# A change to a kernel

A Trainium2 kernel in raw Bass. Each change is traced through the code before it is run; then its result is given, and at the end why.

## The inputs

From the reference program:

~~~python
kernel_name = 'mk_xattn_ffn_d2_seqx_r4_875f87'
~~~

The reference program's inputs, by name, type and shape:

~~~text
x: float32 [8, 256, 256]
ctx_1024: float32 [8, 256, 256]
mask_BxSxS2_bf0: bool [8, 256, 256]
L0_xattn_Wq: float32 [256, 256]
L0_xattn_Wk: float32 [256, 256]
L0_xattn_Wv: float32 [256, 256]
L0_xattn_Wout: float32 [256, 256]
L0_xattn_b_out: float32 [256]
L0_ffn_Wg: float32 [256, 16]
L0_ffn_bg: float32 [16]
L0_ffn_bias: float32 [16]
L0_ffn_W1: float32 [16, 256, 512]
L0_ffn_b1: float32 [16, 512]
L0_ffn_W2: float32 [16, 512, 256]
L0_ffn_b2: float32 [16, 256]
L1_xattn_Wq: float32 [256, 256]
L1_xattn_bq: float32 [256]
L1_xattn_Wk: float32 [256, 256]
L1_xattn_bk: float32 [256]
L1_xattn_Wv: float32 [256, 256]
L1_xattn_bv: float32 [256]
L1_xattn_Wo: float32 [256, 256]
L1_xattn_bo: float32 [256]
L1_ffn_ln_g: float32 [256]
L1_ffn_ln_b: float32 [256]
L1_ffn_Wr: float32 [256, 7]
L1_ffn_W1: float32 [7, 256, 1024]
L1_ffn_W3: float32 [7, 256, 1024]
L1_ffn_W2: float32 [7, 1024, 256]
L1_ffn_W1s: float32 [256, 1024]
L1_ffn_W3s: float32 [256, 1024]
L1_ffn_W2s: float32 [1024, 256]
~~~

## The kernel

This version passes the check below. Parts that the changes do not touch are left out, as marked.

~~~python
from contextlib import ExitStack, contextmanager
import numpy as np
import concourse.bass as bass
from concourse import mybir
F32 = mybir.dt.float32
F32R = mybir.dt.float32r
BF16 = mybir.dt.bfloat16
I32 = mybir.dt.int32
U32 = mybir.dt.uint32
U8 = mybir.dt.uint8
ALU = mybir.AluOpType
ACT = mybir.ActivationFunctionType
AX = mybir.AxisListType
P = 128
B, S, D = 8, 256, 256
T = B * S
NT = T // P
TPB = S // P
DC = D // P
H = 16
DK = D // H
# ... lines 22 to 24 left out
STACK_Q = (0, 0, 0, 1, 1, 2)
STACK_K = (0, 1, 2, 0, 1, 0)
KS = len(STACK_Q) * DK
G = 4
KT = KS + 2 * G
NG = H // G
ROWS = P // G
# ... lines 32 to 58 left out
def alloc(nc, ctx):
    def sb(name, shape, dt=F32):
        return ctx.enter_context(nc.sbuf_tensor(name, shape, dt))
# ... lines 62 to 68 left out
    m["before"] = sb("before", [P, P], BF16)
    m["minus"] = sb("minus", [P, G, S], BF16)
# ... lines 71 to 90 left out
def load_stack(eng, stack, j, parts_dram, w, n, loaded, only=range(PARTS)):
# ... lines 92 to 98 left out
def free(u):
    return u + 1
def ready(u, n=0):
    return u + 1 + n
def attend_block(nc, m, a, layer, W, parts_dram, vals, fill, ctxT, x=None, masks=None, ye=None, constants=False, ahead=None, router=None):
    causal = masks is not None
    KINDS = (1, 0)
    biased = "bq" in W
    ctx = ExitStack()
    with ctx:
        def sb(name, shape, dt=F32):
            return ctx.enter_context(nc.sbuf_tensor(f"{name}_{layer}", shape, dt))
        signal = ctx.enter_context(signals(nc, m["resting"]))
        def sem(name):
            return signal(f"{name}_{layer}")
        pool_stepped, pool_splits = sem("pool_stepped"), [0]
        measured = sem("measured")
        def sems(name, n=2):
            return [sem(f"{name}{j}") for j in range(n)]
        RING = 2
        if ahead is None:
            wk, wv, wq, wo = (sb(n, [P, DC, D]) for n in ("wk", "wv", "wq", "wo"))
            bo = sb("bo", [P, D])
            cst = sb("cst", [P, 2, DC, S])
        else:
            wk, wv, wq, wo, bo, bias, bvb, cst = (ahead[n] for n in ("wk", "wv", "wq", "wo", "bo", "bias", "bvb", "cst"))
# ... lines 125 to 130 stand in the diff
        share = sb("share", [P, 2, TPB, G])
        on = sb("on", [P, 2, TPB, H, DK])
        oT = sb("oT", [P, DC, S])
        stats = sb("stats", [P, TPB, 6])
        mv = sb("mv", [P, TPB, 2])
        row_stats = sb("row_stats", [P, NT + 2 * TPB, 6])
        mean_var = sb("mean_var", [P, NT + 2 * TPB, 2])
        spread = sb("spread", [P, NT])
        bits = sb("bits", [P, NT])
        near = sb("near", [P, NT])
        rstd = sb("rstd", [P, NT])
        offset = sb("offset", [P, NT])
        warm = sb("warm", [P, 1])
        h = sb("h", [P, 2, TPB, D])
        hT = sb("hT", [P, 2, DC, S])
        full = sb("full", [P, 2, len(KINDS), DC, S])
        rest = sb("rest", [P, len(KINDS), DC, S])
        parts = sb("cut", [P, 2, len(KINDS), PARTS, DC, S], BF16)
        if ye is not None:
# ... lines 150 to 156 left out
        ps = ctx.enter_context(nc.psum_tensor(f"att_ps_{layer}", [P, 8, 512], F32))
        SB, TB, OB, MB, XB = 0, 2, 4, 6, 7
# ... lines 159 to 175 left out
        top_ready, top_turned, row_ready = sem("top_ready"), sem("top_turned"), sem("row_ready")
        scoredT, exped, valued, o_ready = sem("scoredT"), sem("exped"), sem("valued"), sem("o_ready")
# ... lines 178 to 181 left out
        AHEAD = 2 * H
# ... lines 183 to 188 left out
        UNITS = [(0, 0, 4), (1, 0, 2), (1, 2, 2)] if causal else [(t, x, 2) for t in range(TPB) for x in (0, 2)]
        NU = len(UNITS)
# ... lines 191 to 195 left out
        def after(at):
            n, j, r, g = at
            return (n, j, r, g + 1) if g + 1 < NG else (n + 1, 1 - j, r + j, 0)
        def prior(at):
            n, j, r, g = at
            return (n, j, r, g - 1) if g else (n - 1, 1 - j, None, NG - 1)
        def group(at):
            return at[0] * NG + at[3]
        def unit_bank(at, u):
            return SB + (at[3] * NU + u) % RING
        def fed(n):
            return not isinstance(n, int) or n + FEED < B
        def normed_ahead(n):
            return not isinstance(n, int) or n + NORM < B
        def batches(eng, batch):
            batch(0, 0, 0, True, False)
            with eng.Fori(0, (B - NORM - 1) // 2) as i:
                batch(2 * i + 1, 1, i, False, False)
                batch(2 * i + 2, 0, i + 1, False, False)
            for n in range(B - NORM, B):
                batch(n, n % 2, n // 2, False, n == B - 1)
        def by_query(at):
            return ps[:, OB + at[3] % 2, S:2 * S].rearrange("p (t x r) -> p t x r", t=TPB, x=G)
        def early(f):
# ... lines 220 to 227 stand in the diff
            return fed(n)
        def xres_tile(n, t):
            return m["xres"][:, bass.ds(n * TPB + t, 1), :].rearrange("p a d -> p (a d)")
        def split(eng, f, w):
            j, at = f % 2, KINDS.index(w)
            whole, r, pt = full[:, j, at], rest[:, at], parts[:, j, at]
            eng.wait_ge(taken[w], f + 1)
            if f >= 2:
                eng.wait_ge(parts_stored[j], 16 * len(KINDS) * (f // 2))
            first = eng.tensor_copy(pt[:, 0], whole)
            eng.drain()
            eng.tensor_tensor(r, whole, pt[:, 0], ALU.subtract)
            eng.drain()
            second = eng.tensor_copy(pt[:, 1], r)
            eng.drain()
            third = eng.tensor_tensor(pt[:, 2], r, pt[:, 1], ALU.subtract)
            if f == 0 and w == 0:
                first.then_inc(piece_ready, 1)
                second.then_inc(piece_ready, 1)
            third.then_inc(parts_ready[w], 1)
# ... lines 248 to 274 left out
        def root(eng, f, n):
            def of(ap, lo=f * TPB):
                return ap[:, lo:lo + n * TPB]
# ... lines 278 to 301 left out
        def _(sp):
# ... lines 303 to 336 left out
            def first_queries():
# ... lines 338 to 341 left out
                for part in range(PARTS):
                    sp.wait_ge(pieces_stored[part], 16)
                    load_stack(sp, qs, 0, parts_dram, 0, 0, stacks_loaded[0], (part,))
# ... lines 345 to 358 left out
            for f in range(FEED, B):
# ... lines 360 to 362 left out
                sp.wait_ge(scoredT, (f + 1) * H)
# ... lines 364 to 372 left out
        def _(pool):
# ... lines 374 to 385 left out
            def values(n):
                pool.wait_ge(v_taken, n + 1)
                if n >= 2:
                    pool.wait_ge(valued, (n - 1) * NG + 2)
                for t in range(TPB):
                    to = v[:, n % 2, t, :, 0:DK]
                    if biased:
                        last = pool.tensor_tensor(to, vals[:, n * TPB + t], bvb[:].rearrange("p (h d) -> p h d", h=H), ALU.add)
# ... lines 394 to 396 left out
            def join_bias(f):
                pool.wait_ge(h_ready, f + 1)
                xt = m["xres"][:, f * TPB:(f + 1) * TPB]
                pool.tensor_tensor(xt, xt, bo[:].unsqueeze(1).to_broadcast([P, TPB, D]), ALU.add).then_inc(bo_joined, 1)
# ... lines 401 to 403 left out
            if constants:
# ... lines 405 to 409 left out
                for part in range(2):
                    pool.drain()
                    last = pool.affine_select(out=m["minus"][:], in_=m["minus"][:], compare_op=ALU.not_equal, fill=-1.0,
                                              base=-(KS + part * G), pattern=[[-1, G], [0, S]], channel_multiplier=1)
# ... lines 414 to 452 left out
            for n in range(B):
# ... lines 454 to 461 left out
                if fed(n):
                    if ye is not None:
                        split_stepwise(pool, f, 1)
                    else:
                        split(pool, f, 1)
# ... lines 467 to 470 left out
                if fed(n):
                    split(pool, f, 0)
# ... lines 473 to 481 left out
        def _(dve):
# ... lines 483 to 495 left out
            def reduce(at, u):
                qt, x0, heads = UNITS[u]
                dve.wait_ge(scored, ready(group(at) * NU + u))
                src = ps[:, unit_bank(at, u), :].rearrange("p (h k) -> p h k", h=heads)[:, :, 0:keys(qt)]
                dve.tensor_reduce(tops_at(at[3])[:, qt, x0:x0 + heads], src, AX.X, ALU.max).then_inc(reduced, 1)
            def tops(at):
                g = at[3]
                tp, pt = tops_at(g), top_parts[:, g % 2]
                floor = FLOOR if causal else -3e38
                dve.drain()
                dve.tensor_scalar(pt[:, :, 0], tp, floor, None, ALU.max)
                dve.drain()
                dve.scalar_tensor_tensor(out=pt[:, :, 1], in0=tp, scalar=floor, in1=pt[:, :, 0], op0=ALU.max, op1=ALU.subtract).then_inc(top_ready, 1)
            def normalize(at):
                n, j, r, g = at
                dve.wait_ge(o_turned, ready(group(at)))
# ... lines 512 to 519 left out
                dve.tensor_tensor(on[:, j, :, g * G:(g + 1) * G, :], by_query(at)[:, :, :, 0:DK],
                                  dst.unsqueeze(3).to_broadcast([P, TPB, G, DK]), ALU.mult).then_inc(normed, 1)
            def residual(n):
                dve.wait_ge(bo_joined, n + 1)
                dve.wait_ge(out_made, n + 1)
                xt = m["xres"][:, bass.ds(n * TPB, TPB), :]
                dve.tensor_tensor(xt, xt, ps[:, XB, :].rearrange("p (t d) -> p t d", t=TPB), ALU.add).then_inc(out_taken, 1)
            def statistics(n, t):
                dve.bn_stats(stats[:, t, :], xres_tile(n, t))
            def aggregate(n):
                dve.drain()
                for t in range(TPB):
                    dve.bn_aggr(mv[:, t, :], stats[:, t, :])
                dve.drain()
                moved = dve.tensor_copy(m["mv"][:, bass.ds(n * TPB, TPB), :], mv[:])
                if isinstance(n, int) and n == B - 2:
                    moved.then_inc(measured, 1)
            def set_keys(j):
                for g in range(NG):
                    last = dve.tensor_copy(ks[KS:KT, j, g * G:(g + 1) * G, :], m["minus"][KS:KT])
                last.then_inc(keys_set, 1)
            def batch(n, j, r, first, last):
                f = n + NORM
# ... lines 543 to 555 stand in the diff
                                dve.drain()
                            combine(f, t, c)
                        if g == 1 and gathered and u < TPB:
                            if u == 0:
                                dve.drain()
                            moments(f, u, (1 - j,))
                        if g in (0, 1) and first and ye is None:
                            if g == 0 and u == 0:
                                dve.wait_ge(x_loaded[2], 16)
                            for i in range(2 * (g * NU + u), min(2 * (g * NU + u + 1), (B - NORM) * TPB)):
                                moments(NORM + i // TPB, i % TPB)
                        if g == 3 and u == 0 and not first:
                            residual(n - 1)
                            dve.drain()
# ... lines 570 to 576 stand in the diff
                        set_keys(1)
                    if g == 1 and gathered:
                        dve.drain()
                        averages(f, (1 - j,)).then_inc(spread_ready, 1)
                    if g == 1 and first and ye is None:
                        dve.drain()
                        for i in range(NORM, B):
                            closing = averages(i)
                        closing.then_inc(spread_ready, 1)
                    if g == 3 and not first:
                        aggregate(n - 1)
            def prepare(f, n, k):
                for i in range(f, f + n):
                    if ye is not None:
                        rows_back(dve, i)
                        for c in range(2):
                            if c:
                                dve.drain()
                            for t in range(TPB):
# ... lines 596 to 612 left out
            if ye is not None:
                dve.memset(v[:], 1.0).then_inc(v_cleared, 1)
                set_keys(0)
                set_keys(1)
                split(dve, 0, 1)
                prepare(0, 1, 1)
                split(dve, 1, 1)
                split(dve, 0, 0)
                prepare(1, 1, 2)
                prepare(NORM - 1, 1, 3)
            else:
                prepare(0, 1, 1)
                split(dve, 0, 1)
                prepare(1, NORM - 1, 2)
                split(dve, 0, 0)
                if constants:
                    dve.wait_ge(minus_ready, 1)
                set_keys(0)
                if causal:
# ... lines 632 to 642 stand in the diff
            dve.drain()
            for t in range(TPB):
                statistics(B - 1, t)
            aggregate(B - 1)
        @block.scalar
        def _(act):
            lead(act, exped, RING)
            def norm_rows(f, j, t):
                if t == 0:
                    if ye is not None:
                        act.wait_ge(root_ready, f + 1)
                    elif isinstance(f, int):
                        act.wait_ge(root_ready, (1, 2, 2, 3)[min(f, NORM)])
                    else:
                        act.wait_ge(root_ready, 3)
                    if not (isinstance(f, int) and f < 2):
                        act.wait_ge(h_turned, f - 1)
                i = bass.ds(f * TPB + t, 1)
                last = act.activation(h[:, j, t, :], xres_tile(f, t), ACT.Identity, scale=rstd[:, i], bias=offset[:, i])
                if t == TPB - 1:
                    last.then_inc(h_ready, 1)
            def take_turned(f, j):
# ... lines 665 to 667 left out
                act.activation(hT[:, j].rearrange("p c s -> p (c s)"), ps[:, place(f, OB), :], ACT.Copy).then_inc(hT_ready, 1)
            def take_whole(f, j, w):
                bank, to = place(f, (TB, SB)[w]), full[:, j, KINDS.index(w)]
# ... lines 671 to 676 left out
                else:
                    last = act.activation(to.rearrange("p c s -> p (c s)"), ps[:, bank, :], ACT.Copy)
                last.then_inc(taken[w], 1)
            def take_values(f):
                act.wait_ge(v_made, f + 1)
                act.activation(vals[:, bass.ds(f * TPB, TPB), :, :],
                               ps[:, place(f, OB), :].rearrange("p (t h d) -> p t h d", t=TPB, h=H), ACT.Copy).then_inc(v_taken, 1)
            def take(at):
                g = at[3]
                act.wait_ge(valued, ready(group(at), 2))
                act.wait_ge(normed, free(group(at)))
                act.activation(o[:, g % 2], ps[:, OB + g % 2, 0:S], ACT.Copy).then_inc(o_ready, 1)
            def take_all(n):
                act.wait_ge(all_turned, n + 1)
                act.activation(oT[:].rearrange("p c s -> p (c s)"), ps[:, XB, :], ACT.Copy).then_inc(all_taken, 1)
            def take_unit(n, j, slot):
                kind, f = TAKEN.get(slot), n + FEED
                if kind is None or not comes(n, kind):
                    return
                if kind == "k":
                    take_whole(f, j, 1)
                elif kind == "rows":
                    take_turned(f, j)
                elif kind == "q":
                    take_whole(f, j, 0)
                elif kind == "v":
                    take_values(f)
                elif kind == "all":
                    take_all(n - 1)
# ... lines 706 to 716 stand in the diff
                        take_unit(n, j, slot)
                        act.wait_ge(scoredT, ready(n * H + slot, AHEAD))
# ... lines 719 to 724 stand in the diff
                act.activation(rstd[:, some], spread[:, some], ACT.Sqrt).then_inc(root_made, 1)
            if ye is not None:
                act.wait_ge(ahead["loaded"], ahead["count"])
                act.activation(warm[:], m["ident"][:, 0:1], ACT.Sqrt)
                for f in range(FEED):
                    take_whole(f, f, 1)
                    take_values(f)
            square_root(0, 1, 1)
            for f in range(FEED):
                if ye is None and f:
                    take_whole(f, f, 1)
                for t in range(TPB):
                    norm_rows(f, f, t)
                if ye is None and f == 0:
                    take_whole(f, f, 1)
                take_turned(f, f)
                if f and ye is not None:
                    square_root(NORM - 1, 1, 3)
                    act.activation(warm[:], offset[:, 0:1], ACT.Exp)
                take_whole(f, f, 0)
                if f == 0:
                    square_root(1, 1 if ye is not None else NORM - 1, 2)
                if ye is None:
# ... lines 748 to 753 stand in the diff
        @block.tensor
        def _(pe):
            lead(pe, valued, 2)
            lead(pe, scoredT, AHEAD)
            def turn_rows(f, j):
                pe.wait_ge(h_ready, f + 1)
                for t in range(TPB):
                    for c in range(DC):
                        last = pe.transpose(ps[:, place(f, OB), c * S + t * P:c * S + (t + 1) * P], h[:, j, t, c * P:(c + 1) * P], m["ident"][:])
                last.then_inc(h_turned, 1)
            def make_queries(f, j, dh):
                if dh == 0:
                    pe.wait_ge(hT_ready, f + 1)
                for c in range(DC):
                    last = pe.matmul(ps[:, place(f, TB), dh * S:(dh + 1) * S], wq[:, c, dh * P:(dh + 1) * P], hT[:, j, c, :],
                                     start=c == 0, stop=c == DC - 1)
                if dh == DC - 1:
                    last.then_inc(made[0], 1)
# ... lines 772 to 783 left out
                if t == TPB - 1:
                    last.then_inc(v_made, 1)
            def score(at, u):
                n, j, r, g = at
                qt, x0, heads = UNITS[u]
                if g == 0 and u == 0:
                    pe.wait_ge(stacks_loaded[j], 16 * len(STACK_Q) * 2 * (r + 1))
                    if causal:
                        pe.wait_ge(shut_ready, n + 1)
                pe.wait_ge(reduced, free(group(at) * NU + u))
                for x1 in range(heads):
                    hd = g * G + x0 + x1
                    out = ps[:, unit_bank(at, u), x1 * 512 // heads:x1 * 512 // heads + keys(qt)]
                    last = pe.matmul(out, qs[0:KS, j, hd, qt * P:(qt + 1) * P], ks[0:KS, j, hd, 0:keys(qt)], start=True, stop=not causal)
                    if causal:
                        last = pe.matmul(out, m["identb"][:], closed(n, 0, qt, 0, keys(qt)), start=False, stop=True)
                last.then_inc(scored, 1)
            def closed(n, w, t, lo, hi):
                return shut[:, w, bass.ds(n, 1), t, lo:hi].rearrange("p a k -> p (a k)")
# ... lines 803 to 811 stand in the diff
                n, j, r, g = at
                hd = g * G + x0
                if x0 == 0:
                    pe.wait_ge(row_ready, ready(group(at)))
                if x0 == 0 and g == 0:
                    pe.wait_ge(keys_set, 1 if ye is None and isinstance(n, int) and n == 0 else 2)
                pe.wait_ge(exped, free(n * H + hd))
                col = 0
                for kt in range(TPB):
                    q0 = first_q(kt)
                    out = ps[:, TB + x0 % RING, col:col + S - q0]
                    col += S - q0
                    last = pe.matmul(out, ks[:, j, hd, kt * P:(kt + 1) * P], qs[:, j, hd, q0:S], start=True, stop=not causal)
                    if causal:
                        last = pe.matmul(out, m["identb"][:], closed(n, 1, kt, q0, S), start=False, stop=True)
                last.then_inc(scoredT, 1)
            def value(at):
                n, j, r, g = at
                if g == 0:
                    pe.wait_ge(v_ready, n + 1)
                pe.wait_ge(normed, free(group(at)))
                pe.wait_ge(exped, ready(n * H + g * G + G - 1, RING))
                for kt in range(TPB):
                    q0 = first_q(kt)
                    for x0 in range(G):
                        last = pe.matmul(ps[x0 * ROWS:(x0 + 1) * ROWS, OB + g % 2, q0:S], v[:, j, kt, g * G + x0, :],
                                         probs[:, g % 2, x0, kt * S:kt * S + S - q0], start=kt == 0, stop=kt == TPB - 1,
                                         tile_position=(0, x0 * ROWS))
                last.then_inc(valued, 1)
            def turn_o(at):
                g = at[3]
                pe.wait_ge(o_ready, ready(group(at)))
# ... lines 844 to 846 left out
            def turn_all(n, j):
                pe.wait_ge(normed, ready(n * NG + NG - 1, 2))
# ... lines 849 to 860 left out
            def feed(n, j, r, slot):
                if slot not in SLOTS or not comes(n, SLOTS[slot][0]):
                    return
                kind, half = SLOTS[slot]
                f = n + FEED
                first = isinstance(n, int) and n == 0
                if kind == "k":
                    if half == 0:
                        pe.wait_ge(v_taken, f)
                    make_keys(f, j, r + 1, half)
                elif kind == "rows":
                    pe.wait_ge(taken[1], f + 1)
                    turn_rows(f, j)
                elif kind == "all":
                    if fed(n):
                        pe.wait_ge(hT_ready, f + 1)
                    else:
                        pe.wait_ge(out_taken, n)
                        pe.wait_ge(v_taken, B)
                    turn_all(n - 1, 1 - j)
                elif kind == "q":
                    if half == 0 and not first:
                        pe.wait_ge(all_taken, n)
                    make_queries(f, j, half)
                elif kind == "out":
                    if half == 0 and fed(n):
                        pe.wait_ge(taken[0], f + 1)
                    project(n - 1, half)
                elif kind == "v":
                    if half == 0 and first:
                        pe.wait_ge(taken[0], f + 1)
                    elif half == 0:
                        pe.wait_ge(out_taken, n + 1)
                    make_values(f, j, half)
# ... lines 895 to 924 stand in the diff
            if ahead is None:
                pe.wait_ge(wk_loaded, 16)
            else:
                pe.wait_ge(ahead["loaded"], ahead["count"])
            if ye is not None:
                for f in range(FEED):
                    for c in range(DC):
                        make_keys(f, f, 0, c)
                    for t in range(TPB):
                        make_values(f, f, t)
            for f in range(FEED):
                if ye is None:
                    for c in range(DC):
                        make_keys(f, f, 0, c)
                else:
                    pe.wait_ge(v_taken, f + 1)
                turn_rows(f, f)
                if f and ye is not None:
                    pe.wait_ge(taken[1], FEED)
                    for u in range(RING):
                        score((0, 0, 0, 0), u)
                if f == 0 and ahead is None:
                    pe.wait_ge(wq_loaded, 16)
                for c in range(DC):
                    make_queries(f, f, c)
                if ye is None:
                    if f == 0:
                        pe.wait_ge(wv_loaded, 16)
                    for t in range(TPB):
                        make_values(f, f, t)
            if ye is None:
                for w in KINDS:
                    pe.wait_ge(taken[w], FEED)
            pe.wait_ge(v_taken, FEED)
            if constants:
# ... lines 960 to 965 stand in the diff
            turn_o(ended)
            pe.wait_ge(out_taken, B)
            turn_all(B - 1, 1)
            for t in range(TPB):
                project(B - 1, t)
def route_block(nc, m, layer, E, a, hall, router, shared=None, biases=None, rows=None, W=None, ctxT=None, ahead=None):
    ctx = ExitStack()
    with ctx:
        def sb(name, shape, dt=F32):
            return ctx.enter_context(nc.sbuf_tensor(f"{name}_r{layer}", shape, dt))
        signal = ctx.enter_context(signals(nc, m["resting"]))
        def sem(name):
            return signal(f"{name}_r{layer}")
        def sems(name, n=2):
            return [sem(f"{name}{j}") for j in range(n)]
        capped = layer == 1
        N2 = 2 * NT
        wr, w_loaded = router["wr"], router["loaded"]
        bias = lng = router["table"]
# ... lines 985 to 1014 left out
        ps = ctx.enter_context(nc.psum_tensor(f"route_ps_{layer}", [P, 8, 512], F32))
        TB, LB, RB, CB, WB = 0, 2, 4, 5, 6
        QUARTERS = 1 if capped else 4
        BQ, TQ = B // QUARTERS, NT // QUARTERS
# ... lines 1019 to 1069 left out
        def _(act):
            act.wait_ge(var_ready, 1)
            act.activation(m["rstd"][:, LAST_ROWS], m["rstd"][:, LAST_ROWS], ACT.Sqrt).then_inc(root_ready, 1)
            def take_across(n):
                act.wait_ge(across_made, n + 1)
                act.activation(across[:, n], ps[0:E, WB + n % 2, 0:S], ACT.Copy).then_inc(across_ready, 1)
            for n in range(B):
# ... lines 1077 to 1080 left out
                act.activation(hT[:, j].rearrange("p c s -> p (c s)"), ps[:, TB + j, :], ACT.Copy).then_inc(hT_ready[j], 1)
# ... lines 1082 to 1087 left out
        def _(pe):
            pe.wait_ge(w_loaded, loads)
            def turn(n):
# ... lines 1091 to 1094 left out
                for t in range(TPB):
                    for c in range(DC):
                        last = pe.transpose(ps[:, TB + j, c * S + t * P:c * S + (t + 1) * P], hall[:, n * TPB + t, c * P:(c + 1) * P], m["ident"][:])
                last.then_inc(turned[j], 1)
            ranks = ps[:, RB, 0:N2 * E].rearrange("p (c t e) -> p c t e", c=2, t=NT)
            def rank(q):
                pe.wait_ge(picked, q + 1)
                lo, hi = q * TQ, (q + 1) * TQ
                pe.matmul(ranks[:, :, lo:hi], m["before"][:], pick[:, :, lo:hi], start=q == 0, stop=False, skip_group_check=True)
                for t in range(lo, min(hi, NT - 1)):
                    n = NT - 1 - t
                    pe.matmul(ranks[:, :, t + 1:NT], m["ones"][:], pick[:, :, t].unsqueeze(2).to_broadcast([P, 2, n, E]),
# ... lines 1107 to 1145 left out
            pe.matmul(ranks[:, 1], m["ones"][:], firsts[:].unsqueeze(1).to_broadcast([P, NT, E]),
                      start=False, stop=True, skip_group_check=True).then_inc(ranks_made, 1)
        @block.vector
        def _(dve):
# ... lines 1150 to 1154 left out
            def norm(n):
# ... lines 1156 to 1163 left out
                if capped:
                    dve.drain()
                    dve.tensor_tensor(hn[:, n], hn[:, n], lng[:, 0].unsqueeze(1).to_broadcast([P, TPB, D]), ALU.mult)
                    dve.drain()
                    last = dve.tensor_tensor(hall[:, n * TPB:(n + 1) * TPB], hn[:, n], lng[:, 1].unsqueeze(1).to_broadcast([P, TPB, D]), ALU.add)
# ... lines 1169 to 1171 left out
            def pick_two(q):
                tiles = slice(q * TQ, (q + 1) * TQ)
                def over_tiles(ap):
                    return ap.unsqueeze(1).to_broadcast([P, TQ, E])
                def over_experts(ap):
                    return ap.unsqueeze(2).to_broadcast([P, TQ, E])
# ... lines 1178 to 1211 left out
            def over_all(ap):
                return ap.unsqueeze(1).to_broadcast([P, N2, E])
# ... lines 1214 to 1220 left out
            else:
                dve.wait_ge(totals_made, 1)
                then(dve.tensor_reduce(load[:], ps[:, CB, 0:TQ * E].rearrange("p (t e) -> p e t", t=TQ), AX.X, ALU.add))
                then(dve.tensor_tensor(full[:], load[:].unsqueeze(2).to_broadcast([P, E, NT]), steps[:].unsqueeze(1).to_broadcast([P, E, NT]), ALU.is_gt))
                then(dve.tensor_reduce(nblk[:], full[:], AX.X, ALU.add))
                then(dve.tensor_tensor(cum[:], nblk[:].unsqueeze(1).to_broadcast([P, E, E]), upto[:], ALU.mult))
# ... lines 1227 to 1247 left out
            else:
# ... lines 1249 to 1253 left out
                then(dve.tensor_tensor(past[:], last_blk[:].unsqueeze(1).to_broadcast([P, NB0, E]), blocks[:].unsqueeze(2).to_broadcast([P, NB0, E]), ALU.is_le))
# ... lines 1255 to 1257 left out
def experts0_block(nc, m, a, rows, ye, b1, b2, b_loaded):
    ctx = ExitStack()
    with ctx:
        def sb(name, shape, dt=F32):
            return ctx.enter_context(nc.sbuf_tensor(f"{name}_e0", shape, dt))
# ... lines 1263 to 1281 left out
        ps = ctx.enter_context(nc.psum_tensor("e0_ps", [P, 8, 512], F32))
        XB, HB, YB, OB = 0, 2, 4, 6
# ... lines 1284 to 1301 left out
        def _(sp):
            def load(i, j):
                n = RING * i + j
                e = sp.value_load(m["block_expert"][0:1, bass.ds(n, 1)], min_val=0, max_val=E0 - 1)
                sp.wait_ge(y_made, free(n))
# ... lines 1307 to 1313 left out
        def _(pool):
            pool.wait_ge(owners_ready, 1)
            for n in range(NB0):
                pool.wait_ge(turned, free(n))
                pool.indirect_dma_start(x[:, n % RING], None, rows, bass.IndirectOffsetOnAxis(ap=owner[:, n:n + 1], axis=0)).then_inc(x_loaded[n % RING], 16)
        @block.scalar
        def _(act):
# ... lines 1321 to 1326 left out
            def hide(i, j):
                n = RING * i + j
                e = act.value_load(m["block_expert"][0:1, bass.ds(n, 1)], min_val=0, max_val=E0 - 1)
                act.wait_ge(hid_made, ready(n, MADE))
                act.wait_ge(y_made, free(n) + Y_MADE - 2)
# ... lines 1332 to 1335 left out
            def store(i, j):
                n = RING * i + j
                act.wait_ge(y_ready, ready(n, 2))
# ... lines 1339 to 1352 left out
        def _(dve):
# ... lines 1354 to 1366 left out
            for k in range(0, 2 * NT, MARKS):
                some, t = slice(k, k + MARKS), k % NT
                dve.tensor_tensor(in_block[:, some], m["count"][:, 0:NB0].unsqueeze(1).to_broadcast([P, MARKS, NB0]),
                                  blk[:, some].unsqueeze(2).to_broadcast([P, MARKS, NB0]), ALU.is_equal).then_inc(blocks_marked, 1)
                dve.tensor_tensor(in_lane[:, some], m["count"][:].unsqueeze(1).to_broadcast([P, MARKS, P]),
                                  lane[:, some].unsqueeze(2).to_broadcast([P, MARKS, P]), ALU.is_equal)
                dve.drain()
                dve.tensor_tensor(tokens[:, some, 1], in_block[:, some],
                                  m["tile_of"][:, t:t + MARKS].unsqueeze(2).to_broadcast([P, MARKS, NB0]), ALU.mult).then_inc(tiles_ready, 1)
# ... lines 1376 to 1381 left out
            def take_rows(i, j):
                n = RING * i + j
                dve.wait_ge(turned, ready(n, TURNED))
                dve.wait_ge(hid_made, free(n))
                dve.tensor_copy(xT[:, j % 2].rearrange("p c s -> p (c s)"), ps[:, XB + j % 2, 0:DC * P]).then_inc(xT_ready, 1)
            def take_sums(i, j):
                n = RING * i + j
                e = dve.value_load(m["block_expert"][0:1, bass.ds(n, 1)], min_val=0, max_val=E0 - 1)
                dve.wait_ge(y_made, ready(n, Y_MADE))
# ... lines 1391 to 1404 left out
        def _(pe):
# ... lines 1406 to 1408 left out
            def turn(i, j):
                n = RING * i + j
                pe.wait_ge(x_loaded[j], 16 * (i + 1))
                pe.wait_ge(xT_ready, free(n))
# ... lines 1413 to 1415 left out
            def first(i, j):
                n = RING * i + j
                pe.wait_ge(w_loaded[j], 16 * (i + 1))
                pe.wait_ge(xT_ready, ready(n, 2))
                pe.wait_ge(hid_ready, free(n))
# ... lines 1421 to 1424 left out
            def second(i, j):
                n = RING * i + j
                pe.wait_ge(hid_ready, ready(n, 2))
                pe.wait_ge(y_ready, free(n))
# ... lines 1429 to 1431 left out
            def round_of(i, known):
                for j in range(min(known, RING)):
                    if j + 1 < known:
                        first(*at(i, j + 1))
# ... lines 1436 to 1447 left out
            first(0, 0)
# ... lines 1449 to 1451 left out
def experts1_block(nc, m, a, hall, xe, ye, out, sw, sw_loaded):
    ctx = ExitStack()
    with ctx:
        def sb(name, shape, dt=F32):
            return ctx.enter_context(nc.sbuf_tensor(f"{name}_e1", shape, dt))
# ... lines 1457 to 1474 left out
        ps = ctx.enter_context(nc.psum_tensor("e1_ps", [P, 8, 512], F32))
        AB, BB, YB, XB = 0, 2, 4, 7
# ... lines 1477 to 1528 left out
        def _(sp):
            def load(v, c, row):
                sp.wait_ge(w_cut, free(routed(v, c)))
# ... lines 1532 to 1586 left out
        def _(act):
            primed(act, y_taken[0])
            def shared_high(c):
                act.activation(swp[:, c, 0], sw[:, c], ACT.Copy).then_inc(sw_high, 1)
            def weights_high(v, c):
                act.wait_ge(w_loaded[c % 2], 16 * ((v - FIRST) * (FC1 // 2) + c // 2 + 1))
                act.wait_ge(second_done, (v * FC1 + c) * 2 + 2)
                act.activation(wp[:, c % 2, 0], w[:, c % 2], ACT.Copy).then_inc(w_high, 1)
            act.wait_ge(sw_loaded, 16)
            shared_high(0)
            def rows_high(lot, half):
                act.wait_ge(x_staged, ready(lot.round0 + staged_by(lot, half), 1))
                act.activation(xT[:, 0, :, halves(lot, half)], staged[:, :, halves(lot, half)], ACT.Copy).then_inc(x_high, 1)
            def take_y(lot, bank):
                act.wait_ge(second_done, ready(lot.v * UN + UN - 2 + bank, 4))
                last = act.activation(y[:, 2 * bank:2 * bank + 2].rearrange("p n d -> p (n d)"), ps[:, YB + bank], ACT.Copy)
# ... lines 1603 to 1606 left out
            def body(lot, row, following, previous):
                v = lot.v
                for u in range(UN):
                    k, n = v * UN + u, lot.rows[u % 2]
                    act.wait_ge(first_done, ready(k, 1))
                    act.wait_ge(mixed, free(k))
                    act.activation(act_a[:, u % 2, 0:n], ps[:, AB + u % 2, 0:n], ACT.Silu).then_inc(silu_ready, 1)
                    act.wait_ge(mixed, ready(k, 2))
                    act.wait_ge(second_done, k + 3)
                    act.activation(hidp[:, u % 2, 0, 0:n], hid[:, u % 2, 0:n], ACT.Copy).then_inc(hid_high, 1)
# ... lines 1617 to 1636 left out
        def _(dve):
# ... lines 1638 to 1641 left out
            def shared_rest(c):
                dve.wait_ge(sw_high, ready(c))
                dve.tensor_tensor(swp[:, c, 1], sw[:, c], swp[:, c, 0].bitcast(F32), ALU.subtract).then_inc(sw_cut, 1)
            def weights_rest(v, c):
                dve.wait_ge(w_high, ready(routed(v, c)))
                dve.tensor_tensor(wp[:, c % 2, 1], w[:, c % 2], wp[:, c % 2, 0].bitcast(F32), ALU.subtract).then_inc(w_cut, 1)
            def stage(lot, r):
                dve.wait_ge(x_turned, ready(lot.round0 + r, 1))
                at = lot.first_row[r] if lot.tiles else r * 2 * P
                dve.tensor_copy(staged[:, :, at:at + 2 * P], ps[:, XB, :].rearrange("p (c t) -> p c t", c=DC)).then_inc(x_staged, 1)
            def rows_rest(lot, half):
                dve.drain()
                dve.wait_ge(x_high, ready(lot.v * 2 + half))
                rows = halves(lot, half)
                dve.tensor_tensor(xT[:, 1, :, rows], staged[:, :, rows], xT[:, 0, :, rows].bitcast(F32), ALU.subtract).then_inc(x_cut, 1)
            def shared_joins(lot, lo, hi):
                xt = m["xres"][:, lot.tiles[lo]:lot.tiles[lo] + hi - lo].rearrange("p n d -> p (n d)")
                return dve.tensor_tensor(xt, xt, ps[:, YB + lo // 2:YB + hi // 2].rearrange("p b f -> p (b f)"), ALU.add)
# ... lines 1660 to 1666 left out
            def finish(lot):
                v = lot.v
                if lot.tiles:
                    dve.drain()
                    dve.wait_ge(second_done, ready(v * UN + UN - 2, 4))
                    shared_joins(lot, 0, 2)
                    dve.wait_ge(second_done, ready(v * UN + UN - 1, 4))
                    shared_joins(lot, 2, lot.count).then_inc(y_taken[1], 1)
                else:
                    dve.wait_ge(second_done, ready(v * UN + UN - 1, 4))
# ... lines 1677 to 1685 left out
            def body(lot, row, following, previous):
                v = lot.v
                for u in range(UN):
                    k, n = v * UN + u, lot.rows[u % 2]
                    dve.drain()
                    dve.wait_ge(silu_ready, ready(k))
                    dve.tensor_tensor(hid[:, u % 2, 0:n], act_a[:, u % 2, 0:n], ps[:, BB + u % 2, 0:n], ALU.mult).then_inc(mixed, 1)
                    dve.wait_ge(hid_high, ready(k))
# ... lines 1694 to 1725 left out
        def _(pe):
# ... lines 1727 to 1729 left out
            def turn(lot, r):
# ... lines 1731 to 1736 left out
                pe.wait_ge(x_staged, free(lot.round0 + r))
# ... lines 1738 to 1741 left out
            def first(lot, u):
                v, c, half = lot.v, u // 2, u % 2
                t0, n = lot.first_row[half], lot.rows[half]
                if half == 0 and lot is S0:
                    pe.wait_ge(sw_cut, ready(c))
                elif half == 0 and not lot.tiles:
                    pe.wait_ge(w_cut, ready(routed(v, c), 2))
                if c == 0:
                    pe.wait_ge(x_cut, ready(v * 2 + half))
                pe.wait_ge(mixed, free(v * UN + u))
# ... lines 1752 to 1757 left out
            def second(lot, u):
                v, c, half = lot.v, u // 2, u % 2
                pe.wait_ge(hid_cut, ready(v * UN + u))
# ... lines 1761 to 1774 left out
            def body(lot, row, following, previous):
                for u in range(UN):
                    first(lot, u)
# ... lines 1778 to 1786 left out
def two_layers(nc, a, out):
    with ExitStack() as ctx:
# ... lines 1789 to 1802 left out
        with nc.sbuf_tensor("vals_0", [P, NT, H, DK], F32) as vals:
            attend_block(nc, m, a, 0, W[0], parts[0], vals, (xe1,), a["ctxT"], x=a["x"], masks=a["masks"], constants=True, router=routers[0])
        with ExitStack() as layer, signals(nc, m["resting"]) as signal:
            def sb(scope, name, shape, dt=F32):
                return scope.enter_context(nc.sbuf_tensor(f"{name}_ahead", shape, dt))
# ... lines 1808 to 1817 left out
            with nc.sbuf_tensor("vals_1", [P, NT, H, DK], F32) as vals:
# ... lines 1819 to 1859 left out
~~~

## The check

Each version is built for the chip and then run in the instruction-level simulator with its race detector on. The run must end, and the outputs must be finite and agree with the reference within bounds. A version can fail by a data race, a semaphore race, a deadlock, NaN or inf, wrong values, a read of memory that it has not written, or a refusal by the build. The simulator fills memory that was never written with NaN and refuses most reads of bytes that still belong to an earlier tile.

## Change 1, to the kernel above

~~~diff
--- before.py
+++ after.py
@@ -125,6 +125,7 @@
         qs, ks = sb("qs", [KT, 2, H, S], BF16), sb("ks", [KT, 2, H, S], BF16)
         stacks = (qs, ks)
         top_parts = sb("top_parts", [P, 2, TPB, 2, G], BF16)
+        row_tops = sb("row_tops", [P, 2, TPB, G])
         probs = sb("probs", [P, 2, G, TPB * S])
         v = sb("v", [P, 2, TPB, H, ROWS])
         o = sb("o", [P, 2, S])
@@ -220,8 +221,10 @@
             return isinstance(f, int) and f < FEED
         def place(f, bank):
             return bank + f if early(f) else XB
+        def turned_tops(lo, hi):
+            return ps[KS:KT, MB, lo:hi]
         def tops_at(g):
-            return ps[:, MB, (g % 2) * TPB * G:(g % 2 + 1) * TPB * G].rearrange("p (t x) -> p t x", t=TPB)
+            return row_tops[:, g % 2]
         def comes(n, kind):
             if kind in ("all", "out"):
                 return not (isinstance(n, int) and n == 0)
@@ -543,13 +546,13 @@
                 gathered = ye is not None and normed_ahead(n)
                 for g in range(NG):
                     at = (n, j, r, g)
-                    more, started = not (last and g == NG - 1), not (first and g == 0)
+                    more, started = not (last and g >= NG - 2), not (first and g == 0)
                     for u in range(NU):
                         if g == 0 and u == 0 and gathered:
                             rows_back(dve, f)
                             dve.wait_ge(root_ready, f - 1)
                         if more:
-                            reduce(after(at), u)
+                            reduce(after(after(at)), u)
                         if g == 0 and gathered:
                             t, c = u % TPB, u // TPB
                             if u == TPB:
@@ -570,7 +573,7 @@
                         if g == 3 and u and not first and u <= TPB:
                             statistics(n - 1, u - 1)
                     if more:
-                        tops(after(at))
+                        tops(after(after(at)))
                     if started:
                         normalize(prior(at))
                     if g == 2 and first and ye is None:
@@ -632,11 +635,12 @@
                     dve.wait_ge(later_ready, 1)
                     close(dve, 0)
                 split(dve, 1, 1)
-            for u in range(NU):
-                reduce((0, 0, 0, 0), u)
-            tops((0, 0, 0, 0))
-            if ye is None:
-                split(dve, 1, 0)
+            for g in range(2):
+                for u in range(NU):
+                    reduce((0, 0, 0, g), u)
+                tops((0, 0, 0, g))
+                if ye is None and g == 0:
+                    split(dve, 1, 0)
             batches(dve, batch)
             normalize((B - 1, 1, None, NG - 1))
             residual(B - 1)
@@ -706,11 +710,6 @@
             def batch(n, j, r, first, last):
                 for g in range(NG):
                     at = (n, j, r, g)
-                    act.wait_ge(top_turned, ready(group(at)))
-                    act.activation(qs[KS:KT, j, g * G:(g + 1) * G, :], ps[KS:KT, TB, 0:S].unsqueeze(1).to_broadcast([2 * G, G, S]),
-                                   ACT.Copy).then_inc(row_ready, 1)
-                    if not (first and g == 0):
-                        take(prior(at))
                     act.wait_ge(valued, free(group(at)))
                     for x0 in range(G):
                         slot = g * G + x0
@@ -719,6 +718,16 @@
                         act.activation(probs[:, g % 2, x0, 0:WIDE], ps[:, TB + x0 % RING, 0:WIDE], ACT.Exp, scale=DK ** -0.5).then_inc(exped, 1)
                         if slot in H_SLOTS and fed(n):
                             norm_rows(n + FEED, j, H_SLOTS.index(slot))
+                        if x0 == 1:
+                            if not (first and g == 0):
+                                take(prior(at))
+                            if not (last and g == NG - 1):
+                                set_rows(after(at))
+            def set_rows(at):
+                n, j, r, g = at
+                act.wait_ge(top_turned, ready(group(at)))
+                act.activation(qs[KS:KT, j, g * G:(g + 1) * G, :], turned_tops(0, S).unsqueeze(1).to_broadcast([2 * G, G, S]),
+                               ACT.Copy).then_inc(row_ready, 1)
             def square_root(f, n, k):
                 some = slice(f * TPB, (f + n) * TPB)
                 act.wait_ge(var_ready, k)
@@ -748,6 +757,7 @@
                     take_values(f)
             if ye is None:
                 act.activation(warm[:], offset[:, 0:1], ACT.Exp)
+            set_rows((0, 0, 0, 0))
             batches(act, batch)
             take((B - 1, 1, None, NG - 1))
             take_all(B - 1)
@@ -803,9 +813,8 @@
             def turn_tops(at):
                 n, j, r, g = at
                 pe.wait_ge(top_ready, ready(group(at)))
-                pe.wait_ge(exped, free(n * H + g * G))
                 for t in range(TPB):
-                    last = pe.matmul(ps[KS:KT, TB, t * P:(t + 1) * P], top_parts[:, g % 2, t].rearrange("p a g -> p (a g)"),
+                    last = pe.matmul(turned_tops(t * P, (t + 1) * P), top_parts[:, g % 2, t].rearrange("p a g -> p (a g)"),
                                      m["identb"][:], start=True, stop=True, tile_position=(0, KS))
                 last.then_inc(top_turned, 1)
             def scoreT(at, x0):
@@ -895,30 +904,31 @@
             def batch(n, j, r, first, last):
                 for g in range(NG):
                     at = (n, j, r, g)
-                    more, started = not (last and g == NG - 1), not (first and g == 0)
+                    more, started = not (last and g >= NG - 2), not (first and g == 0)
                     def score_next(u):
                         if more and u < NU:
-                            score(after(at), u)
+                            score(after(after(at)), u)
                     if first and g == NG - 1 and ahead is None:
                         pe.wait_ge(wo_loaded, 16)
                     score_next(0)
-                    turn_tops(at)
-                    if started:
-                        value(prior(at))
-                    score_next(1)
                     scoreT(at, 0)
                     feed(n, j, r, g * G)
                     if ye is not None and first and g == 0:
                         pe.wait_ge(taken[0], FEED)
                     scoreT(at, 1)
+                    if started:
+                        value(prior(at))
+                    score_next(1)
+                    feed(n, j, r, g * G + 1)
+                    if not (last and g == NG - 1):
+                        turn_tops(after(at))
+                    scoreT(at, 2)
                     score_next(2)
-                    feed(n, j, r, g * G + 1)
+                    feed(n, j, r, g * G + 2)
+                    scoreT(at, 3)
+                    score_next(3)
                     if started:
                         turn_o(prior(at))
-                    scoreT(at, 2)
-                    score_next(3)
-                    feed(n, j, r, g * G + 2)
-                    scoreT(at, 3)
                     feed(n, j, r, g * G + 3)
             if constants:
                 pe.wait_ge(ident_ready, 1)
@@ -960,6 +970,10 @@
                 pe.wait_ge(identb_ready, 1)
             for u in range(0 if ye is None else RING, NU):
                 score((0, 0, 0, 0), u)
+            score((0, 0, 0, 1), 0)
+            turn_tops((0, 0, 0, 0))
+            for u in range(1, NU):
+                score((0, 0, 0, 1), u)
             batches(pe, batch)
             ended = (B - 1, 1, None, NG - 1)
             value(ended)
~~~

### Trace

1. The hunks.
- New SBUF tile `row_tops` [P, 2, TPB, G], fp32.
- `turned_tops` is `ps[KS:KT, MB, lo:hi]`, bank 6, partitions 96..103. `tops_at` moves from bank MB to `row_tops[:, g % 2]`.
- DVE `batch`: `reduce` and `tops` run two groups ahead; `more` ends at `g >= NG - 2` of the last batch.
- DVE prologue: groups 0 and 1 are reduced; `split(dve, 1, 0)` sits between them.
- ACT: the `qs[KS:KT]` copy and `take` leave the top of the group and follow the exp of `x0 == 1`, as `take(prior(at))` and `set_rows(after(at))`. Prologue gains `set_rows((0, 0, 0, 0))`.
- `turn_tops` drops `pe.wait_ge(exped, free(n * H + g * G))` and writes bank MB instead of TB.
- PE `batch` is reordered and scores two groups ahead. Prologue scores group 1 and turns the tops of group 0.

2. Numbers. DK = 16, KS = 96, KT = 104, NG = 4, groups k = 0..31. NU = 3 (causal) or 4. `row_tops` is 2·2·4·4 = 64 bytes per partition. fp32 SBUF output of `tensor_reduce` is legal. The matmul output starts at partition 96 with `tile_position=(0, KS)` as before.

3. Counts. Scores: prologue 2 groups, loop k = 0..29 scoring k+2, 32 in all; DVE reduces the same. `turn_tops` and `set_rows`: prologue group 0, loop k = 0..30 for k+1, 32 each. `after(after((7,1,3,1)))` = (7,1,3,3). `after(after((1,1,i,2)))` = (2,0,i+1,0), whose wait `16 * len(STACK_Q) * 2 * (r + 1)` matches the r = i+1 of batch 2. `unit_bank` keeps alternating: group 0 of NU = 3 uses 0,1,0, group 1 uses 1,0,1.

4. `row_tops`. Written by `reduce` for g, read by `tops` after `dve.drain()`. The slot g % 2 is rewritten two groups later, after the two drains of `tops` for g+1. For causal, UNITS cover (qt 0, heads 0..3), (qt 1, 0..1), (qt 1, 2..3), so all 8 values per slot are written before the read.

5. Bank MB, is the dropped wait needed? `turn_tops(k+1)` overwrites what `set_rows(k)` read. In PE order `scoreT(at, 0)` of group k comes first and waits `row_ready >= ready(group(at))` = k+1, the increment of `set_rows(k)`. That closes the overwrite. `set_rows` waits `top_turned >= ready(group)` for the read. `tops_at` no longer uses MB, so DVE is off that bank in the printed lines.

6. `top_parts` slot g % 2. DVE `tops(m+2)` rewrites what `turn_tops(m)` read. `turn_tops(m)` is issued in PE group m-1; the scores of m+2 come later, the last unit in group m. `tops(m+2)` follows `reduce` waiting `scored`, and the Trainium skill, page TensorE, states that matmuls complete in program order. For m = 0, `turn_tops((0,0,0,0))` precedes the score of group 2 in the same way. Ordered.

7. `qs[KS:KT, j, g*G:(g+1)*G]`. `set_rows(k+1)` writes rows last read by `scoreT` two batches earlier, ahead of `turn_tops(k+1)` on PE. `score` reads `qs[0:KS]` only. No overlap.

8. Cycle among PE, ACT, DVE in group k. `scoreT(k,2)` waits `exped >= slot+1` with lead 2, the exp of x0 = 0; `scoreT(k,3)` needs exp x0 = 1, issued before `take`. `take(k-1)` waits `valued >= k+2`, given by `value(k-1)` after `scoreT(k,1)`, which needs `normed >= k` (lead 2, so `normalize(k-3)`) and the exps of group k-1. `set_rows(k+1)` needs `turn_tops(k+1)`, which needs `tops(k+1)` from DVE group k-1. ACT's `valued >= free(k)` = k+1 means `value(k-2)`, issued in group k-1. `turn_o(k-1)` follows `take(k-1)`. None of these closes a loop.

9. Does `feed` stall on `normalize`? `turn_all(n-1)` waits `normed >= (n-1)·4+3+1+2`, that is `normalize` of the last group of batch n-1, run at the end of DVE group 4n after `reduce` of all NU units of group 4n+2 and `turn_o(4n-1)`. Both now sit before `feed(g*G+3)`. A slot for "all" among 0..2 would be a cycle. SLOTS is left out. The `feed` waits show the order k, rows, all, q, out, v, with "k" using halves, so "all" is at best fourth, slot 3, which follows `turn_o`. No cycle follows from that order.

10. Bank OB. `value(k-1)` writes columns 0:S of bank OB+(k-1)%2, ACT `take` reads them, `turn_o` writes S:2S, `normalize` reads. `value` waits `normed` for k-3, `turn_o` waits `o_ready`, `normalize` waits `o_turned`. These waits stand unchanged and are indifferent to the move.

11. Earlier need for stacks. `score` of group 0 of batch n+1 now issues at g = 2 of batch n and waits `stacks_loaded[j]`. SP waits `scoredT >= (f + 1) * H` in a loop whose other lines are left out. With AHEAD = 32, batch f's load needs 16f+16-32 real increments, the end of batch f-2. That is reached before batch f-1 begins, so g = 2 can be served. Parts for batch f come from `feed` in batch f-FEED; with FEED = 2 (stacks double-buffered, `early(f)` banks bank+f) that is also batch f-2.

12. Prologue, batch 1's parts. In the `ye is None` case `split(dve, 1, 0)` waits `taken[0] >= 2`, given by ACT before `set_rows`. PE: `score((0,0,0,1), 0)` waits `reduced >= NU+1`, with lead 2 the reduce of unit NU-2. `turn_tops` needs `tops(0)`. Unit 1 of group 1 needs the last reduce of group 0; unit 2 needs `reduce` of group 1 unit 0, after the split. All arrive.

13. Prologue, early banks. `place(f, TB)` for f = 1 is bank 3, read by `take_whole(1,1,0)`. With `ye` set, `scoreT(at, 0)` writes bank 2, and `pe.wait_ge(taken[0], FEED)` still precedes `scoreT(at, 1)` on bank 3. Bank 2 is covered by `row_ready >= 1`, since `set_rows(0)` follows `take_whole(0,0,0)` on ACT's FIFO queue. `value` on bank 4 first runs in group 1, after `v_taken >= FEED`.

14. Causal mask. `score` of batch n waits `shut_ready >= n + 1` two groups before batch n starts. The producers `close` are left out; the printed DVE call stands in the prologue before any reduce.

15. Semaphore counts: the waits on `scored`, `reduced`, `top_ready`, `top_turned` and `row_ready` each keep one incrementing engine and their index formula, so each value names one increment.

16. Weighing. No printed line yields a race, a cycle or a changed value; the max and the row written per group are the same data, earlier. The riskiest new access is `turn_tops` overwriting bank MB without its old wait, closed by `pe.wait_ge(row_ready, ready(group(at)))` in `scoreT`. The residual risk is a hang through the unprinted slot table or stack loads. The forecast is a pass.

Verdict before the run: it passes the check (chance of passing: 72 in 100).

### Result

The version passed the check. It also gave the right result on a Trainium2 chip.

## Why change 1 passed

A near version failed with a data race:

~~~text
PsumBankConflict: PSUM bank conflict (core 0): DVE WRITE(att_ps_0) and the earlier PE WRITE(att_ps_0) both use PSUM bank 6, partitions 96-127, and nothing orders them: the earlier instruction is PE instruction #58 and engine DVE is only synchronized with PE instructions through #56.
Prior Instruction I-1935 :  PE Matmult out=[dt.float32@att_ps_0_set+396672:[[4096, 8], [1, 128]]] in=[dt.bfloat16@identb_set:[[128, 128], [1, 128]], dt.bfloat16@top_parts_0_set+8:[[32, 128], [1, 8]]] start_tensor_calc=True stop_tensor_calc=True tile_size=(128, 32) tile_position=(0, 96)  update:S[top_turned_0]++1
[cut]
~~~

From that version to this one:

~~~diff
--- before.py
+++ after.py
@@ -126,4 +126,5 @@
         stacks = (qs, ks)
         top_parts = sb("top_parts", [P, 2, TPB, 2, G], BF16)
+        row_tops = sb("row_tops", [P, 2, TPB, G])
         probs = sb("probs", [P, 2, G, TPB * S])
         v = sb("v", [P, 2, TPB, H, ROWS])
@@ -222,7 +223,7 @@
             return bank + f if early(f) else XB
         def turned_tops(lo, hi):
-            return ps[KS:KT, MB, S + lo:S + hi]
+            return ps[KS:KT, MB, lo:hi]
         def tops_at(g):
-            return ps[:, MB, (g % 2) * TPB * G:(g % 2 + 1) * TPB * G].rearrange("p (t x) -> p t x", t=TPB)
+            return row_tops[:, g % 2]
         def comes(n, kind):
             if kind in ("all", "out"):
~~~

The place most open to a fault is PSUM bank 6 (`MB`). The change makes `turn_tops` write `ps[KS:KT, MB, lo:hi]`, partitions 96 to 103, while VectorE reduces two groups ahead. Bank 6 was where `reduce` wrote its maxima through `tops_at(g)`, on all 128 partitions. The line that keeps it right is `return row_tops[:, g % 2]`, which moves those maxima to SBUF, so `reduce` and `tops` leave bank 6.

The near version kept `tops_at` in bank 6, columns 0 to 15, and placed `turned_tops` at `S + lo:S + hi`, columns 256 to 511. The bytes are disjoint, yet the message names a VectorE write and the matmul I-1935 (`update:S[top_turned_0]++1`) on bank 6, partitions 96-127, with nothing ordering them. The VectorE write is likely the `tensor_reduce` in `reduce`. In the prologue `score((0, 0, 0, 1), 0)` precedes `turn_tops((0, 0, 0, 0))`, so the `reduce` waiting on that `scored` value is not ordered after the turn.

The rule is in the message and in the Trainium skill, page PSUM: two engines on one bank and 32-partition quadrant collide even at different addresses. In the original kernel `turn_tops` wrote bank `TB`, so it never met `reduce` in bank 6. The near version on a chip: not run.

The trace in hindsight. Step 5 decided it: `tops_at` leaves bank 6, and `row_ready` in `scoreT` orders the overwrite. It ranked the dropped wait as the main risk and did not state the bank and quadrant rule.

Step 11 gives "16f+16-32 real increments, the end of batch f-2" as what batch f's load waits for. With f starting at `FEED` = 2, the wait (f+1)·16 = 48 less the lead of 32 is 16 increments, the end of batch 0, so that figure holds; the step stands but rested on left-out lines and a guessed `FEED`. 

Steps 9 and 14 also rested on left-out lines (`SLOTS`, `close`). The pass settles those hang doubts.

To carry over. When a matmul output is moved into a PSUM bank, list every other engine that touches that bank and quadrant, even at disjoint columns, and either find the wait that orders each pair or confirm the other user has left the bank.
